# A change to a kernel

A Trainium2 kernel in raw Bass. Each change is traced through the code before it is run; then its result is given, and at the end why.

## The inputs

The reference program's inputs, by name, type and shape:

~~~text
x: float32 [3125, 256]
src: int32 [50000]
dst: int32 [50000]
L0_gnn_W1: float32 [256, 256]
L0_gnn_a1_src: float32 [4, 64]
L0_gnn_a1_dst: float32 [4, 64]
L0_gnn_b1: float32 [256]
L0_gnn_ln_g: float32 [256]
L0_gnn_ln_b: float32 [256]
L0_gnn_W2: float32 [256, 256]
L0_gnn_a2_src: float32 [1, 256]
L0_gnn_a2_dst: float32 [1, 256]
L0_gnn_b2: float32 [256]
L0_mix_ln1_g: float32 [256]
L0_mix_ln1_b: float32 [256]
L0_mix_Wx: float32 [256, 256]
L0_mix_bx: float32 [256]
L0_mix_Wq: float32 [32, 4]
L0_mix_Wk: float32 [32, 4]
L0_mix_Wv: float32 [32, 32]
L0_mix_Wo: float32 [256, 256]
L0_mix_bo: float32 [256]
L0_mix_ln2_g: float32 [256]
L0_mix_ln2_b: float32 [256]
L0_mix_W1: float32 [256, 1024]
L0_mix_b1: float32 [1024]
L0_mix_W2: float32 [1024, 256]
L0_mix_b2: float32 [256]
L0_ffn_Wg: float32 [256, 8]
L0_ffn_bg: float32 [8]
L0_ffn_bias: float32 [8]
L0_ffn_W1: float32 [8, 256, 512]
L0_ffn_b1: float32 [8, 512]
L0_ffn_W2: float32 [8, 512, 256]
L0_ffn_b2: float32 [8, 256]
~~~

## The kernel

This version passes the check below. Parts that the changes do not touch are left out, as marked.

~~~python
from contextlib import ExitStack, contextmanager
import concourse.bass as bass
from concourse import mybir
F32 = mybir.dt.float32
I32 = mybir.dt.int32
U32 = mybir.dt.uint32
ALU = mybir.AluOpType
ACT = mybir.ActivationFunctionType
AX = mybir.AxisListType
P = 128
N, C, E = 3125, 256, 50000
NT = -(-N // P)
NP = NT * P
LAST = N - (NT - 1) * P
LOOPS = 625
CC = C // P
HEADS1, HID = 4, C // 4
MH, DH, KR = 8, 32, 4
FF = 4 * C
FM = FF // P
EX, ED = 8, 512
# ... lines 22 to 24 left out
HALF = 4
EC = -(-E // (P * 2 * HALF)) * 2 * HALF
BATCH = 4
TILES = -(-(E // P + NT) // (2 * BATCH)) * 2 * BATCH
NB = TILES // BATCH
DEPTH = 4
# ... lines 31 to 36 left out
def blocks_of(nc, engine, k, b):
    _, found = nc.values_load_multi_w_load_instructions(
# ... lines 39 to 41 left out
class Steps:
    def __init__(self, eng, sem):
        self.eng, self.sem, self.n, self.turn = eng, sem, 0, None
    def did(self, ins):
        ins.then_inc(self.sem, 1)
# ... lines 47 to 52 stand in the diff
    @contextmanager
    def loop(self, count, per):
        n0 = self.n
        with self.eng.Fori(0, count) as i:
            self.turn, self.per = i, per
            yield i
            assert self.n - n0 == per, (self.n - n0, per)
        self.n, self.turn = n0 + per * count, None
def build(nc, a, out):
    with ExitStack() as top:
# ... lines 63 to 66 left out
        def sems(stack):
            taken = []
            def sem(name):
# ... lines 70 to 114 left out
def node_phase(nc, a, k, alloc, sems, sorted_edges, table1, mixed):
    with ExitStack() as st:
        sb, sem = alloc(st), sems(st)
        ident, ones, below = k["ident"], k["ones"], k["below"]
        dst_raw, src_raw = sb("dst_raw", [P, EC], I32), sb("src_raw", [P, EC], I32)
# ... lines 120 to 130 stand in the diff
        scratch = sb("pool_scratch", [1, 1])
        xn = sb("xn", [P, NT, C])
        halves, gap, mv = sb("halves", [P, NT, 6]), sb("gap", [P, NT]), sb("mv", [P, NT, 2])
        std, rstd = sb("std", [P, NT]), sb("rstd", [P, NT])
        hn, xcur = sb("hn", [P, C]), sb("xcur", [P, C])
# ... lines 136 to 138 left out
        xnT, hnT, xmT = (sb(n, [P, CC, P]) for n in ("xnT", "hnT", "xmT"))
        wx, wo = sb("wx", [P, CC, C]), sb("wo", [P, CC, C])
# ... lines 141 to 147 stand in the diff
        qm = sb("qm", [P, NT, MH])
        QK = MH * KR
        kT, qT = sb("kT", [QK, NP]), sb("qT", [QK, NP])
        kmax = sb("kmax", [QK, 1])
        qcur, kcur, qTcur = sb("qcur", [P, QK]), sb("kcur", [QK, P]), sb("qTcur", [QK, P])
# ... lines 153 to 157 left out
        ko = sb("ko", [QK, C])
# ... lines 159 to 162 left out
        def pt(name, shape):
            return st.enter_context(nc.psum_tensor(name, shape, F32))
        ps_a, ps_b, ps_c, ps_d = (pt(f"ps_{n}", [P, 512]) for n in "abcd")
# ... lines 166 to 173 left out
        counted, prefixed, slots_set = sem("counted"), sem("prefixed"), sem("slots_set")
        pool_copied, scattered = sem("pool_copied"), [sem(f"scattered{j}") for j in range(2 * HALF)]
        w_set, var_set, std_set = sem("w_set"), sem("var_set"), sem("std_set")
        hn_set, xcur_set, turned = sem("hn_set"), sem("xcur_set"), sem("turned")
# ... lines 178 to 183 left out
        qTcur_set, attn_done, fx_set = sem("qTcur_set"), sem("attn_done"), sem("fx_set")
# ... lines 185 to 188 left out
        with nc.Block() as block:
            @block.sync
            def _(sp):
                sp.wait_ge(edges_pad, 2)
                for name, dst in (("dst", dst_raw), ("src", src_raw)):
                    sp.dma_start(dst[0:P - 1, :], a[name][0:full].rearrange("(p e) -> p e", e=EC)).then_inc(edges_in, 16)
# ... lines 195 to 199 left out
                sp.dma_start(xn[0:LAST, NT - 1, :], a["x"][(NT - 1) * P:N, :]).then_inc(x_in, 16)
# ... lines 201 to 204 left out
                n = 0
                for dst, src in ((gat_w[:, :, 0:C], chunks(a["L0_gnn_W1"])),
# ... lines 207 to 213 stand in the diff
                for j, name in enumerate(("a1_src", "a1_dst", "a2_src", "a2_dst")):
                    sp.dma_start(a_row[:, j, :],
                                 a["L0_gnn_" + name].rearrange("h c -> (h c)").partition_broadcast(P)).then_inc(w_in, 16)
# ... lines 217 to 228 left out
                sp.sem_inc(tab_out, 16)
                with sp.Fori(0, NT) as t:
                    sp.wait_ge(row_set, t + 1)
                    sp.dma_start(table1[bass.ds(t * P, P), :], tabrow[:]).then_inc(tab_out, 16)
                sp.sem_inc(mix_out, 16)
                with sp.Fori(0, NT) as t:
                    sp.wait_ge(mix_set, t + 2)
                    sp.dma_start(mixed[bass.ds(t * P, P), :], mixrow[:]).then_inc(mix_out, 16)
# ... lines 237 to 239 left out
            def _(pool):
# ... lines 241 to 243 left out
                own.link(pool.memset(ones[:], 1.0))
                own.did(pool.affine_select(out=ident[:], in_=ones[:], compare_op=ALU.is_equal, fill=0.0, base=0,
# ... lines 246 to 252 stand in the diff
                own.did(pool.affine_select(out=k["loops"][:], in_=ones[:, 0:NT], compare_op=ALU.is_ge, fill=0.0,
                                           base=LOOPS - 1, pattern=[[-P, NT]], channel_multiplier=-1))
                own.link(pool.memset(headmask[:], 1.0))
                hm = headmask[:].rearrange("q (h d) -> q h d", d=DH)
                own.link(pool.affine_select(out=hm, in_=hm, compare_op=ALU.is_ge, fill=0.0, base=0,
                                            pattern=[[-KR, MH], [0, DH]], channel_multiplier=1))
                own.link(pool.affine_select(out=hm, in_=hm, compare_op=ALU.is_ge, fill=0.0, base=KR - 1,
                                            pattern=[[KR, MH], [0, DH]], channel_multiplier=-1))
# ... lines 261 to 284 left out
            def _(dve):
# ... lines 286 to 289 left out
                dve.memset(xn[:, NT - 1, :], 0.0).then_inc(zeroed, 1)
# ... lines 291 to 298 left out
                dve.wait_ge(consts, 11)
                own.did(dve.tensor_copy(pair[:, :, 0], src_raw[:]))
# ... lines 301 to 310 stand in the diff
                link(dve.tensor_copy(tl_i[:], tl[:]))
                link(dve.tensor_scalar(tl_i[:], tl_i[:], 7, None, ALU.arith_shift_right))
# ... lines 313 to 325 stand in the diff
                for layer, w, heads in ((0, gat_w, HEADS1), (1, k["gat2_w"], 1)):
                    for side in range(2):
                        for c in range(CC):
                            link(dve.tensor_tensor(prod[:], w[:, c, 0:C], a_row[:, 2 * layer + side, :], ALU.mult))
                            link(dve.tensor_reduce(w[:, c, C + side * heads:C + (side + 1) * heads],
                                                   prod[:].rearrange("p (h d) -> p h d", h=heads), AX.X, ALU.add))
                dve.sem_inc(w_set, 1)
# ... lines 333 to 336 left out
                def normed(dst, t):
                    return dve.tensor_scalar(dst, tile_of(xn, t), mv[:, bass.ds(t, 1), 0:1].rearrange("p o c -> p (o c)"),
                                             rstd[:, bass.ds(t, 1)], ALU.subtract, ALU.mult)
# ... lines 340 to 381 left out
                dve.tensor_tensor(q[:], q[:], qm[:].unsqueeze(3).to_broadcast([P, NT, MH, KR]), ALU.subtract).then_inc(q_set, 1)
                link(dve.tensor_reduce(kmax[:], kT[:, 0:N], AX.X, ALU.max))
                dve.tensor_scalar(kmax[:], kmax[:], -1.0, None, ALU.mult).then_inc(kmax_set, 1)
                dve.wait_ge(qexp_set, 1)
# ... lines 386 to 391 stand in the diff
                    dve.wait_ge(qk_turned, t + 2)
                    dve.wait_ge(kv_done, t + 1)
                    copy(qT[:, bass.ds(t * P, P)], ps_a[0:QK, 0:P]).then_inc(qT_set, 1)
                    dve.tensor_copy(ek[:], ps_b[:, 0:QK]).then_inc(qT_set, 1)
                dve.wait_ge(kv_done, NT + 2)
                link(dve.reciprocal(kvr[:], ps_c[0:QK, C:C + 1]))
                dve.scalar_tensor_tensor(kv[:], ps_c[0:QK, 0:C], kvr[:, 0:1], headmask[:], ALU.mult, ALU.mult).then_inc(kv_set, 1)
                dve.wait_ge(kv_turned, 1)
# ... lines 400 to 405 stand in the diff
                dve.wait_ge(fx_set, NT + 1)
                moments(dve, own, xn, halves, gap, mv)
                root(3)
                def fn_of(t):
                    dve.wait_ge(fn_turned, t + 1)
                    normed(hn[:], t).then_inc(fn_set, 1)
                def fnT_of(t):
                    dve.wait_ge(fn_turned, t + 2)
                    for c in range(CC):
                        dve.tensor_scalar(hnT[:, c, :], ps_a[:, c * P:(c + 1) * P], bias_cols[:, 3, c:c + 1],
                                          bias_cols[:, 4, c:c + 1], ALU.mult, ALU.add).then_inc(fnT_set, 1)
                def mix_of(t):
                    dve.wait_ge(m_done, t + 3)
                    dve.wait_ge(mix_out, 16 * (t + 1))
                    dve.tensor_tensor(mixrow[:], ps_d[:, 0:C], tile_of(xn, t), ALU.add).then_inc(mix_set, 1)
# ... lines 421 to 432 left out
            def _(act):
# ... lines 434 to 494 left out
            def _(pe):
# ... lines 496 to 503 left out
                def turn(t):
                    pe.wait_ge(hn_set, t + 1)
                    pe.wait_ge(xcur_set, t + 1)
                    for c in range(CC):
                        pe.transpose(ps_a[:, c * P:(c + 1) * P], xcur[:, c * P:(c + 1) * P], ident[:])
                    for c in range(CC):
                        last = pe.transpose(ps_b[:, c * P:(c + 1) * P], hn[:, c * P:(c + 1) * P], ident[:])
                    last.then_inc(turned, 1)
# ... lines 512 to 559 left out
                for c in range(CC):
                    last = pe.matmul(ps_b[0:QK, 0:C], kvT[:, c, :], wo[:, c, :], start=c == 0, stop=c == CC - 1)
                last.then_inc(ko_done, 1)
                pe.wait_ge(ko_set, 1)
                pe.sem_inc(fx_set, 1)
                pe.sem_inc(attn_done, 1)
# ... lines 566 to 573 stand in the diff
                    pe.wait_ge(fnT_set, 2 * t + 2)
                    for c in range(CC):
                        last = pe.transpose(ps_a[:, c * P:(c + 1) * P], hn[:, c * P:(c + 1) * P], ident[:])
# ... lines 577 to 611 left out
def edge_tables(nc, k, alloc, sems, sorted_edges, dst_row, src_row):
    with ExitStack() as st:
        sb, sem = alloc(st), sems(st)
# ... lines 615 to 619 left out
        rows_in, own_s, rows_set, turned = sem("rows_in"), sem("tables_own"), sem("rows_set"), sem("tables_turned")
        rows_out = sem("rows_out")
        with nc.Block() as block:
            @block.sync
            def _(sp):
                sp.dma_start(rows[:].rearrange("t c p w -> t c (p w)"),
                             sorted_edges.rearrange("(c t p) w -> t c (p w)", c=4, p=P)).then_inc(rows_in, 16)
                sp.wait_ge(rows_set, 1)
                sp.dma_start(dst_row.rearrange("(c t p) -> t c p", c=4, p=P), dst_lo[:]).then_inc(rows_out, 16)
                sp.dma_start(src_row.rearrange("(c t p) -> t c p", c=4, p=P), src_lo[:]).then_inc(rows_out, 16)
                sp.wait_ge(rows_out, 32)
            @block.vector
            def _(dve):
# ... lines 633 to 635 left out
                src, dst = rows[:, :, :, 0], rows[:, :, :, 1]
# ... lines 637 to 656 left out
            def _(pe):
                pe.wait_ge(rows_set, 1)
                for j, t in enumerate((src_f, dst_lo, src_hi, block_f)):
                    for c in range(4):
                        last = pe.transpose(ps[j][:, c * TR:(c + 1) * TR], t[:, c, :], k["ident"][0:TR, 0:TR])
                    last.then_inc(turned, 1)
def segment_max(nc, layer, H, k, es, ed, top_e, em, alloc, sems, src_row):
    with ExitStack() as st:
        sb, sem = alloc(st), sems(st)
        def s(name):
            return sem(f"{name}_{layer}")
# ... lines 668 to 670 left out
        src_b = sb("src_b", [P, 2, BATCH * P])
        pick_lo = sb("pick_lo", [P, 2, BATCH * P])
        pick_hi = sb("pick_hi", [P, 2, BATCH, NT])
        picked = sb("picked", [P, BATCH, NT, H])
# ... lines 675 to 681 stand in the diff
        own_s, low_set, low_turned, low_spread = s("max_own"), s("low_set"), s("low_turned"), s("low_spread")
        src_in = [s(f"src_in{y}") for y in range(2)]
        picks_set, fetched, fetch_read = s("picks_set"), s("fetched"), s("fetch_read")
        es_set, dst_set, spread_set, turned, best_set = s("es_set"), s("dst_set"), s("spread_set"), s("spread_turned"), s("best_set")
        picks_free = s("picks_free")
        src_rows = src_row.rearrange("(b n) -> b n", n=BATCH * P)
        with nc.Block() as block:
            @block.sync
            def _(sp):
                def fetch(i, y):
                    b = i * 2 + y
                    sp.wait_ge(picks_free, b + 1)
                    sp.dma_start(src_b[:, y, :], src_rows[bass.ds(b, 1), :].to_broadcast([P, BATCH * P])).then_inc(src_in[y], 16)
                with sp.Fori(0, NB // 2) as i:
                    fetch(i, 0)
                    fetch(i, 1)
                fetch(NB // 2, 0)
            @block.vector
            def _(dve):
# ... lines 701 to 704 left out
                dve.sem_inc(low_set, 1)
                dve.wait_ge(low_turned, 1)
                dve.tensor_reduce(low_row[:], ps_f[0][0:1, 0:P], AX.X, ALU.min).then_inc(low_set, 1)
                dve.wait_ge(low_spread, 1)
# ... lines 709 to 730 stand in the diff
                        if j > 0:
                            at = top_e[:, bass.ds(blocks[j - 1], 1), :].rearrange("p o h -> p (o h)")
                            dve.wait_ge(best_set, BATCH * (b + 2) + j)
                            own.settle()
# ... lines 735 to 781 stand in the diff
                pe.wait_ge(low_set, 1)
                for j in range(BATCH):
                    pe.matmul(ps_v[:, j, 0:H * P], zeros[:, 0:P], zeros[:, 0:H * P], start=True, stop=True).then_inc(turned, 1)
                pe.transpose(ps_f[0][0:1, 0:P], low[:], k["ident"][:]).then_inc(low_turned, 1)
                pe.wait_ge(low_set, 2)
                pe.matmul(ps_f[1][:, 0:1], k["ones"][0:1, :], low_row[:], start=True, stop=True).then_inc(low_spread, 1)
                pe.sem_inc(fetched, 2)
                def fetch(i, y):
                    b = i * 2 + y
                    pe.wait_ge(picks_set, b + 1)
                    pe.wait_ge(fetch_read, b + 1)
                    for j in range(BATCH):
                        last = pe.matmul(ps_f[y][:, j * NT * H:(j + 1) * NT * H], pick_lo[:, y, j * P:(j + 1) * P],
                                         raised[:].rearrange("p t h -> p (t h)"), start=True, stop=True)
                    last.then_inc(fetched, 1)
# ... lines 797 to 806 stand in the diff
                            last = pe.transpose(ps_v[:, j, h * P:(h + 1) * P], spread[:, y, j, h, :], k["ident"][:])
                        last.then_inc(turned, 1)
                fetch(0, 0)
                with pe.Fori(0, NB // 2) as i:
                    step(i, 0)
                    step(i, 1)
def weighted_sum(nc, layer, H, k, em, es, acc, wself, table, alloc, sems, dst_row):
    with ExitStack() as st:
        sb, sem = alloc(st), sems(st)
        def s(name):
            return sem(f"{name}_{layer}")
# ... lines 818 to 822 left out
        to_dst = sb("to_dst", [P, DEPTH, BATCH, P])
# ... lines 824 to 826 left out
        scratch = sb("pool_scratch_h", [1, 1])
# ... lines 828 to 833 left out
        copied, onehots, fetched, ed_read = s("copied"), s("onehots"), s("ed_fetched"), s("ed_read")
# ... lines 835 to 837 left out
        with nc.Block() as block:
            @block.sync
            def _(sp):
                def fetch(i, y):
                    b = i * 2 + y
                    sp.wait_ge(onehots, b + 1)
                    sp.dma_start(dst_b[:, y, :], dst_rows[bass.ds(b, 1), :].to_broadcast([P, BATCH * P])).then_inc(dst_in[y], 16)
                with sp.Fori(0, NB // 2) as i:
                    fetch(i, 0)
                    fetch(i, 1)
                fetch(NB // 2, 0)
            @block.gpsimd
            def _(pool):
                pool.memset(scratch[:], 0.0)
                def gather(i, y):
                    b = i * DEPTH + y
                    pool.wait_ge(summed, BATCH * (b + 1))
                    pool.tensor_copy(cur[:, y, :], k["src_col"][:, bass.ds(b * BATCH, BATCH)]).then_inc(copied, 1)
                    pool.wait_ge(copied, b + 1)
                    pool.tensor_tensor(scratch[:], k["ones"][0:1, 0:1], k["ones"][0:1, 0:1], ALU.add)
                    for j in range(BATCH):
                        pool.indirect_dma_start(rows[:, y, j, :], None, table,
                                                bass.IndirectOffsetOnAxis(cur[:, y, j:j + 1], 0)).then_inc(gathered[y][j], 16)
                with pool.Fori(0, NB // DEPTH) as i:
                    for y in range(DEPTH):
                        gather(i, y)
            @block.vector
            def _(dve):
# ... lines 866 to 881 left out
                    dve.tensor_scalar(to_dst[:, y4, j, :], k["iota_row"][:], k["dst_col"][:, bass.ds(b * BATCH + j, 1)],
                                      None, ALU.is_equal).then_inc(to_dst_set, 1)
# ... lines 884 to 887 left out
                        dve.tensor_scalar(to_edge[:, y, :], dst_b[:, y, :], k["iota_col"][:, 0:1], None, ALU.is_equal).then_inc(onehots, 1)
# ... lines 889 to 896 left out
                def step(i, y4):
# ... lines 898 to 932 left out
            def _(act):
                act.wait_ge(self_set, 1)
                act.activation(wself[:], tself[:], ACT.Exp).then_inc(self_exp, 1)
                with act.Fori(0, NB // DEPTH) as i:
                    for y in range(DEPTH):
                        b = i * DEPTH + y
                        act.wait_ge(logit_set, b + 1)
                        act.activation(rows[:, y, :, C:W], leaky[:, y % 2], ACT.Exp).then_inc(w_set, 1)
                        act.wait_ge(w_set, b + 1)
                        for j in range(BY_ACT):
                            for h in range(H):
                                msg = rows[:, y, j, h * (C // H):(h + 1) * (C // H)]
                                act.activation(msg, msg, ACT.Copy, scale=rows[:, y, j, C + h:C + h + 1]).then_inc(act_msg, 1)
            @block.tensor
            def _(pe):
# ... lines 948 to 961 left out
                def step(i, y4):
# ... lines 963 to 976 left out
def tile_of(t3, t):
    return t3[:, bass.ds(t, 1), :].rearrange("p o c -> p (o c)")
def aggregate(dve, own, H, h1, acc, wself, bias_b):
    link = own.link
# ... lines 981 to 1000 left out
def between_layers(nc, a, k, acc, wself, alloc, sems, table2):
    with ExitStack() as st:
        sb, sem = alloc(st), sems(st)
        h1, gat_w = k["h1"], k["gat2_w"]
        bias_b, hn = sb("gnn_b1_b", [P, C]), sb("on", [P, C])
# ... lines 1006 to 1011 left out
        ps_t = st.enter_context(nc.psum_tensor("ps_t", [P, 512], F32))
        ps_h = st.enter_context(nc.psum_tensor("ps_h", [P, 512], F32))
        b_in, own_s, var_set, std_set, on_set = (sem(n) for n in ("mid_in", "mid_own", "mid_var", "mid_std", "on_set"))
        turned, rT_set, h_done, row_set, h_out, row_out = (sem(n) for n in ("mid_turned", "rT_set", "mid_h", "row2_set", "h2_out", "row2_out"))
        with nc.Block() as block:
            @block.sync
            def _(sp):
                sp.dma_start(bias_b[:], a["L0_gnn_b1"].partition_broadcast(P)).then_inc(b_in, 16)
                with nc.allow_non_contiguous_dma(reason="a bias of a few hundred values, one a partition"):
                    sp.dma_start(g_col[:], a["L0_gnn_ln_g"].rearrange("(c p) -> p c", p=P)).then_inc(b_in, 16)
                    sp.dma_start(b_col[:], a["L0_gnn_ln_b"].rearrange("(c p) -> p c", p=P)).then_inc(b_in, 16)
                sp.sem_inc(row_out, 16)
                with sp.Fori(0, NT) as t:
                    sp.wait_ge(row_set, t + 1)
                    sp.dma_start(table2[bass.ds(t * P, P), :], tabrow[:]).then_inc(row_out, 16)
                sp.wait_ge(row_out, 16 * (NT + 1))
            @block.vector
            def _(dve):
                own = Steps(dve, own_s)
                link = own.link
                link(dve.tensor_tensor(rden[:], acc[:, :, C:C + HEADS1], wself[:], ALU.add))
                link(dve.tensor_scalar(rden[:], rden[:], 1e-30, None, ALU.max))
                link(dve.reciprocal(rden[:], rden[:]))
                dve.wait_ge(b_in, 48)
                aggregate(dve, own, HEADS1, h1, acc, (wself, rden), bias_b)
                moments(dve, own, h1, halves, gap, mv)
                dve.tensor_scalar(rstd[:], mv[:, :, 1], EPS, None, ALU.add).then_inc(var_set, 1)
                dve.wait_ge(std_set, 1)
                link(dve.reciprocal(rstd[:], std[:]))
                with own.loop(NT, 0) as t:
                    dve.wait_ge(turned, t + 1)
                    dve.tensor_scalar(hn[:], tile_of(h1, t), mv[:, bass.ds(t, 1), 0:1].rearrange("p o c -> p (o c)"),
                                      rstd[:, bass.ds(t, 1)], ALU.subtract, ALU.mult).then_inc(on_set, 1)
            @block.scalar
            def _(act):
# ... lines 1047 to 1050 left out
                with act.Fori(0, NT) as t:
                    act.wait_ge(turned, t + 2)
                    for c in range(CC):
                        act.activation(rT[:, c, :], ps_t[:, c * P:(c + 1) * P], ACT.Relu, bias=b_col[:, c:c + 1],
                                       scale=g_col[:, c:c + 1]).then_inc(rT_set, 1)
# ... lines 1056 to 1062 left out
            def _(pe):
                pe.sem_inc(turned, 1)
                with pe.Fori(0, NT) as t:
                    pe.wait_ge(on_set, t + 1)
                    for c in range(CC):
                        last = pe.transpose(ps_t[:, c * P:(c + 1) * P], hn[:, c * P:(c + 1) * P], k["ident"][:])
                    last.then_inc(turned, 1)
                    pe.wait_ge(rT_set, 2 * t + 2)
                    pe.wait_ge(h_out, 3 * t + 3)
                    for c in range(CC):
                        last = pe.matmul(ps_h[:, 0:C + 2], rT[:, c, :], gat_w[:, c, :], start=c == 0, stop=c == CC - 1)
                    last.then_inc(h_done, 1)
def experts(nc, a, k, acc, wself, alloc, sems, mixed, out):
    with ExitStack() as st:
        sb, sem = alloc(st), sems(st)
        r = k["h1"]
        bias_b, hn = sb("gnn_b2_b", [P, C]), sb("rn", [P, C])
# ... lines 1080 to 1083 left out
        assert NT % GROUP == 0 and NT // GROUP % 2 == 1
        add = sb("add", [P, 2, 2, GROUP, C])
        w1, w2 = sb("ffn_w1", [P, EX * CC, ED]), sb("ffn_w2", [P, EX * FE, C])
# ... lines 1087 to 1093 stand in the diff
        c_cur, cT = sb("c_cur", [P, EX]), sb("cT", [EX, P])
        hT = sb("hT", [P, 2, FE, P])
        xT = acc[:].rearrange("p t c -> p (t c)")[:, 0:CC * NP].rearrange("p (c n) -> p c n", c=CC)
# ... lines 1097 to 1102 stand in the diff
                 "w2_done", "added", "stored", "used", "xT_all")
        S = {n: sem("ffn_" + n) for n in names}
        add_in = [sem(f"ffn_add_in{y}") for y in range(2)]
        comb = lg2
        with nc.Block() as block:
            @block.sync
            def _(sp):
                sp.dma_start(bias_b[:], a["L0_gnn_b2"].partition_broadcast(P)).then_inc(S["small_in"], 16)
                sp.dma_start(wg[:], a["L0_ffn_Wg"].rearrange("(c p) n -> p c n", p=P)).then_inc(S["small_in"], 16)
                sp.dma_start(gate_rows[:, 0, :], a["L0_ffn_bg"].rearrange("(o n) -> o n", o=1)).then_inc(S["small_in"], 16)
                sp.dma_start(gate_rows[:, 1, :], a["L0_ffn_bias"].rearrange("(o n) -> o n", o=1)).then_inc(S["small_in"], 16)
# ... lines 1114 to 1132 left out
            def _(dve):
                own = Steps(dve, S["own"])
# ... lines 1135 to 1140 left out
                for gr in range(NT // GROUP):
# ... lines 1142 to 1150 left out
                    dve.sem_inc(S["used"], 1)
# ... lines 1152 to 1154 left out
                link(dve.reciprocal(rstd[:], std[:]))
                def normed(t):
# ... lines 1157 to 1171 stand in the diff
                def largest(src, value, onehot):
                    link(dve.tensor_reduce(value[:], src[:], AX.X, ALU.max))
                    link(dve.tensor_tensor(eq[:], src[:], wide(value), ALU.is_equal))
                    link(dve.tensor_scalar(eq[:], eq[:], -float(EX), float(EX), ALU.mult, ALU.add))
# ... lines 1176 to 1191 left out
                with own.loop(NT, 0) as t:
# ... lines 1193 to 1196 left out
                    dve.tensor_scalar(c_cur[:], tile_of(comb, t), 1.0, None, ALU.mult).then_inc(S["c_set"], 1)
                    for e in range(EX):
                        if e == 3:
                            dve.wait_ge(S["c_turned"], t + 2)
                            dve.tensor_copy(cT[:], ps_c[0:EX, 0:P]).then_inc(S["cT_set"], 1)
                        if e == 5:
                            dve.wait_ge(S["bias_done"], t + 1)
                            add_to(e)
                            dve.tensor_tensor(at, at, ps_t[:, 0:C], ALU.add).then_inc(S["added"], 1)
                        dve.wait_ge(S["w2_done"], EX * t + e + 3)
                        add_to(e + (e >= 5))
                        dve.scalar_tensor_tensor(at, ps_y[e % 2][:, 0:C], comb[:, bass.ds(t, 1), e:e + 1].rearrange("p o c -> p (o c)"),
                                                 at, ALU.mult, ALU.add).then_inc(S["added"], 1)
            @block.scalar
            def _(act):
                act.dma_start(w1[:], a["L0_ffn_W1"].rearrange("e (c p) n -> p (e c) n", p=P)).then_inc(S["w_in"], 16)
# ... lines 1213 to 1224 stand in the diff
                act.wait_ge(S["small_in"], 16 * (5 + EX))
                with act.Fori(0, NT) as t:
                    for e in range(EX):
                        act.wait_ge(S["w1_done"], EX * t + e + 1)
                        act.wait_ge(S["w2_done"], EX * t + e + 1)
                        for f in range(FE):
                            act.activation(hT[:, e % 2, f, :], ps_h[e % 2][:, f * P:(f + 1) * P], ACT.Relu,
                                           bias=b1_col[:, e * FE + f:e * FE + f + 1]).then_inc(S["h_set"], 1)
            @block.tensor
# ... lines 1234 to 1255 stand in the diff
                def up(t, e):
                    pe.wait_ge(S["h_set"], FE * (EX * t + e) + FE)
# ... lines 1258 to 1262 left out
                def tile(t, ends):
                    for e in range(EX):
# ... lines 1265 to 1268 left out
                        if e == 1:
                            pe.wait_ge(S["c_set"], t + 1)
                            pe.transpose(ps_c[0:EX, 0:P], c_cur[:], k["ident"][:]).then_inc(S["c_turned"], 1)
# ... lines 1272 to 1302 left out
~~~

## The check

Each version is built for the chip and then run in the instruction-level simulator with its race detector on. The run must end, and the outputs must be finite and agree with the reference within bounds. A version can fail by a data race, a semaphore race, a deadlock, NaN or inf, wrong values, a read of memory that it has not written, or a refusal by the build. The simulator fills memory that was never written with NaN and refuses most reads of bytes that still belong to an earlier tile. The race detector takes semaphore waits and drains, with what follows from them, as order. Queue order serves between TensorE's matmuls and transposes, except in the row-tile case below; on another engine it does not order a compute instruction's write after an earlier compute instruction's read, whatever the distance. It also counts as data races, when nothing orders them, two engines on one PSUM bank and 32-partition quadrant, reads included; two matmuls from different row tiles of one tiling mode into one bank and quadrant; and two Pool instructions in which different Q7 cores both read or both write the same 16 partitions, the cores being counted from each operand's start partition. A wait on an engine's compute instruction covers its earlier compute instructions. Most reads of SBUF or PSUM bytes last written under another tensor's name are refused, padding included.

## Change 1, to the kernel above

~~~diff
--- before.py
+++ after.py
@@ -47,6 +47,9 @@
         self.n += 1
     def settle(self):
         self.eng.wait_ge(self.sem, self.n if self.turn is None else self.turn * self.per + self.n)
+    def settle_but(self, last):
+        n = self.n - last
+        self.eng.wait_ge(self.sem, n if self.turn is None else self.turn * self.per + n)
     def link(self, ins):
         self.did(ins)
         self.settle()
@@ -120,11 +123,14 @@
         fill = sb("fill", [P, TT, 2], I32)
         pair = sb("pair", [P, EC, 2], I32)
         blk_i = sb("blk_i", [P, EC], I32)
-        blk, mask, rank, slot = (sb(n, [P, EC]) for n in ("blk", "mask", "rank", "slot"))
+        SORTED = 5
+        assert NT % SORTED == 0
+        blk, slot = sb("blk", [P, EC]), sb("slot", [P, EC])
+        mask, rank = sb("mask", [P, SORTED, EC]), sb("rank", [P, SORTED, EC])
         slot_i = sb("slot_i", [P, EC], I32)
         ones_e = sb("ones_e", [P, EC])
-        bnum = sb("bnum", [P, NT + 1])
-        cnt, off, tl = sb("cnt", [P, NT]), sb("off", [P, NT]), sb("tl", [P, NT])
+        bnum = sb("bnum", [P, NT + 3])
+        cnt, off, tl = sb("cnt", [P, NT]), sb("off", [P, NT + 3]), sb("tl", [P, NT])
         tl_i = sb("tl_i", [P, NT], I32)
         cur_slot = sb("cur_slot", [P, 2, HALF], I32)
         cur_pair = sb("cur_pair", [P, 2, HALF, 2], I32)
@@ -141,7 +147,7 @@
         wq, wk, wv = sb("wq", [P, CC, MH * KR]), sb("wk", [P, CC, MH * KR]), sb("wv", [P, CC, C])
         bias_cols = sb("bias_cols", [P, 5, CC])
         b1_col = sb("mix_b1_col", [P, FM])
-        bo_row, b2_row = sb("bo_row", [1, C]), sb("mix_b2_row", [1, C])
+        bo_b, b2_row = sb("bo_b", [P, C]), sb("mix_b2_row", [1, C])
         w1, w2 = sb("mix_w1", [P, CC, FF]), sb("mix_w2", [P, FM, C])
         v1 = sb("v1", [P, NT, C + 1])
         q = sb("q", [P, NT, MH, KR])
@@ -207,7 +213,7 @@
                                  (k["gat2_w"][:, :, 0:C], chunks(a["L0_gnn_W2"])),
                                  (wx[:], chunks(a["L0_mix_Wx"])), (wo[:], chunks(a["L0_mix_Wo"])),
                                  (w1[:], chunks(a["L0_mix_W1"])), (w2[:], chunks(a["L0_mix_W2"])),
-                                 (bo_row[:], a["L0_mix_bo"].rearrange("(o n) -> o n", o=1)),
+                                 (bo_b[:], a["L0_mix_bo"].partition_broadcast(P)),
                                  (b2_row[:], a["L0_mix_b2"].rearrange("(o n) -> o n", o=1))):
                     sp.dma_start(dst, src).then_inc(w_in, 16)
                     n += 1
@@ -246,7 +252,7 @@
                                            pattern=[[-1, P]], channel_multiplier=1))
                 own.did(pool.affine_select(out=below[:], in_=ones[:], compare_op=ALU.is_gt, fill=0.0, base=0,
                                            pattern=[[1, P]], channel_multiplier=-1))
-                for out_, pattern, step in ((k["iota_row"], [[1, P]], 0), (k["iota_col"], [[1, 1]], 1), (bnum, [[1, NT + 1]], 0)):
+                for out_, pattern, step in ((k["iota_row"], [[1, P]], 0), (k["iota_col"], [[1, 1]], 1), (bnum, [[1, NT + 3]], 0)):
                     own.did(pool.iota(out_[:], pattern, base=0, channel_multiplier=step,
                                       allow_small_or_imprecise_dtypes=True))
                 own.did(pool.memset(scratch[:], 0.0))
@@ -301,10 +307,17 @@
                 own.did(dve.tensor_copy(pair[:, :, 1], dst_raw[:]))
                 link(dve.tensor_scalar(blk_i[:], dst_raw[:], 7, None, ALU.arith_shift_right))
                 link(dve.tensor_copy(blk[:], blk_i[:]))
-                with own.loop(NT, 1) as b:
-                    link(dve.tensor_scalar(mask[:], blk[:], bnum[:, bass.ds(b, 1)], None, ALU.is_equal, ALU.add,
-                                           accum_out=cnt[:, bass.ds(b, 1)]))
-                dve.tensor_copy(off[:], cnt[:]).then_inc(counted, 1)
+                for y in range(SORTED):
+                    own.did(dve.memset(mask[:, y, :], 0.0))
+                with own.loop(NT // SORTED, SORTED) as i:
+                    for y in range(SORTED):
+                        b = i * SORTED + y
+                        own.settle_but(SORTED - 1)
+                        own.did(dve.tensor_scalar(mask[:, y, :], blk[:], bnum[:, bass.ds(b, 1)], None, ALU.is_equal, ALU.add,
+                                                  accum_out=cnt[:, bass.ds(b, 1)]))
+                own.settle()
+                link(dve.memset(off[:], 0.0))
+                dve.sem_inc(counted, 1)
                 dve.wait_ge(prefixed, 2)
                 link(dve.tensor_copy(tl_i[:], ps_a[:, 0:NT]))
                 link(dve.tensor_scalar(tl[:], tl_i[:], float(P - 1), None, ALU.add))
@@ -313,13 +326,34 @@
                 link(dve.tensor_copy(tl[:], tl_i[:]))
                 link(dve.tensor_tensor_scan(cnt[:], ones_e[:, 0:NT], tl[:], 0.0, ALU.mult, ALU.add))
                 link(dve.tensor_tensor(cnt[:], cnt[:], tl[:], ALU.subtract))
-                link(dve.scalar_tensor_tensor(off[:], cnt[:], float(P), ps_b[:, 0:NT], ALU.mult, ALU.add))
+                link(dve.scalar_tensor_tensor(off[:, 0:NT], cnt[:], float(P), ps_b[:, 0:NT], ALU.mult, ALU.add))
                 link(dve.tensor_scalar(slot[:], blk[:], float(NT), FAR, ALU.is_equal, ALU.mult))
-                with own.loop(NT, 4) as b:
-                    link(dve.tensor_scalar(mask[:], blk[:], bnum[:, bass.ds(b, 1)], None, ALU.is_equal))
-                    link(dve.tensor_tensor_scan(rank[:], ones_e[:], mask[:], off[:, bass.ds(b, 1)], ALU.mult, ALU.add))
-                    link(dve.tensor_tensor(rank[:], rank[:], mask[:], ALU.mult))
-                    link(dve.tensor_tensor(slot[:], slot[:], rank[:], ALU.add))
+                def mark(b, y):
+                    own.did(dve.tensor_scalar(mask[:, y, :], blk[:], bnum[:, bass.ds(b, 1)], None, ALU.is_equal))
+                def count(b, y):
+                    own.did(dve.tensor_tensor_scan(rank[:, y, :], ones_e[:], mask[:, y, :], off[:, bass.ds(b, 1)], ALU.mult, ALU.add))
+                def keep(y):
+                    own.did(dve.tensor_tensor(rank[:, y, :], rank[:, y, :], mask[:, y, :], ALU.mult))
+                for b in range(3):
+                    mark(b, b)
+                own.settle()
+                for b in range(2):
+                    count(b, b)
+                own.settle()
+                keep(0)
+                own.settle()
+                with own.loop(NT // SORTED, 4 * SORTED) as i:
+                    for y in range(SORTED):
+                        b = i * SORTED + y
+                        own.settle_but(2)
+                        own.did(dve.tensor_tensor(slot[:], slot[:], rank[:, y, :], ALU.add))
+                        own.settle_but(2)
+                        keep((y + 1) % SORTED)
+                        own.settle_but(2)
+                        count(b + 2, (y + 2) % SORTED)
+                        own.settle_but(2)
+                        mark(b + 3, (y + 3) % SORTED)
+                own.settle()
                 link(dve.tensor_scalar(slot[:], slot[:], -1.0, None, ALU.add))
                 dve.tensor_copy(slot_i[:], slot[:]).then_inc(slots_set, 1)
                 dve.wait_ge(w_in, 16 * loads)
@@ -386,6 +420,7 @@
                 link(dve.tensor_reduce(qm[:], q[:], AX.X, ALU.add))
                 link(dve.reciprocal(qm[:], qm[:]))
                 link(dve.tensor_tensor(q[:], q[:], qm[:].unsqueeze(3).to_broadcast([P, NT, MH, KR]), ALU.mult))
+                own.did(dve.tensor_tensor(xn[:], xn[:], bo_b[:].unsqueeze(1).to_broadcast([P, NT, C]), ALU.add))
                 dve.wait_ge(kexp_set, 1)
                 dve.memset(kT[:, N:NP], 0.0).then_inc(qsoft_set, 1)
                 with own.loop(NT, 0) as t:
@@ -400,6 +435,7 @@
                 dve.tensor_copy(kvT[:].rearrange("p c q -> p (c q)"), ps_a[:, 0:CC * QK]).then_inc(kvT_set, 1)
                 dve.wait_ge(ko_done, 1)
                 dve.tensor_copy(ko[:], ps_b[0:QK, 0:C]).then_inc(ko_set, 1)
+                own.settle()
                 with dve.Fori(0, NT) as t:
                     dve.wait_ge(attn_done, t + 2)
                     dve.tensor_tensor(tile_of(xn, t), ps_d[:, 0:C], tile_of(xn, t), ALU.add).then_inc(fx_set, 1)
@@ -566,8 +602,7 @@
                 with pe.Fori(0, NT) as t:
                     pe.wait_ge(qTcur_set, t + 1)
                     pe.wait_ge(fx_set, t + 1)
-                    pe.matmul(ps_d[:, 0:C], qTcur[:], ko[:], start=True, stop=False)
-                    pe.matmul(ps_d[:, 0:C], ones[0:1, :], bo_row[:], start=False, stop=True).then_inc(attn_done, 1)
+                    pe.matmul(ps_d[:, 0:C], qTcur[:], ko[:], start=True, stop=True).then_inc(attn_done, 1)
                 pe.wait_ge(fx_set, NT + 1)
                 def turn_fn(t):
                     pe.wait_ge(fn_set, t + 1)
@@ -675,7 +710,7 @@
         es_e = sb("es_e", [P, 2, BATCH, H])
         spread = sb("spread", [P, 2, BATCH, H, P])
         best = sb("best", [P, BATCH, H])
-        is_dst = sb("is_dst", [P, 2, BATCH, P if H > 1 else 1])
+        is_dst = sb("is_dst", [P, 2, BATCH, P])
         iota_row, iota_col = k["iota_row"], k["iota_col"]
         ps_f = [st.enter_context(nc.psum_tensor(f"ps_f{y}_{layer}", [P, 512], F32)) for y in range(2)]
         ps_v = st.enter_context(nc.psum_tensor(f"ps_v_{layer}", [P, BATCH, 512], F32))
@@ -709,22 +744,12 @@
                 link(dve.tensor_scalar(floor_[:], ps_f[1][:, 0:1], -1.0, None, ALU.add))
                 link(dve.tensor_scalar(raised[:], es[:], floor_[:, 0:1], None, ALU.subtract))
                 link(dve.tensor_tensor(top_e[:], raised[:], k["loops"][:].unsqueeze(2).to_broadcast([P, NT, H]), ALU.mult))
-                dve.sem_inc(picks_free, 2)
                 dve.sem_inc(fetch_read, 2)
                 dve.sem_inc(best_set, BATCH)
-                def picks(i, y):
-                    b = i * 2 + y
-                    dve.wait_ge(src_in[y], (i + 1) * 16)
-                    dve.wait_ge(fetched, b + 1)
-                    dve.tensor_scalar(pick_lo[:, y, :], src_b[:, y, :], iota_col[:, 0:1], None, ALU.is_equal).then_inc(picks_free, 1)
-                    dve.tensor_tensor(pick_hi[:, y], iota_row[:, 0:NT].unsqueeze(1).to_broadcast([P, BATCH, NT]),
-                                      k["hi_col"][:, bass.ds(b * BATCH, BATCH)].unsqueeze(2).to_broadcast([P, BATCH, NT]),
-                                      ALU.is_equal).then_inc(picks_set, 1)
-                def fold(b, between):
+                def fold(b):
                     blocks = blocks_of(nc, mybir.EngineType.DVE, k, b)
                     for j in range(BATCH + 1):
                         if j < BATCH:
-                            between(j)
                             dve.wait_ge(turned, BATCH * (b + 2) + j + 1)
                             dve.tensor_reduce(best[:, j, :], ps_v[:, j, 0:H * P].rearrange("p (h e) -> p h e", h=H), AX.X,
                                               ALU.max).then_inc(best_set, 1)
@@ -735,47 +760,58 @@
                             own.did(dve.tensor_tensor(at, at, best[:, j - 1, :], ALU.max))
                 def step(i, y):
                     b = i * 2 + y
-                    picks(*((i, 1) if y == 0 else (i + 1, 0)))
                     dve.wait_ge(fetched, b + 3)
                     dve.wait_ge(picks_set, b + 1)
                     dve.tensor_tensor(picked[:], ps_f[y][:, 0:BATCH * NT * H].rearrange("p (k t h) -> p k t h", k=BATCH, h=H),
                                       pick_hi[:, y].unsqueeze(3).to_broadcast([P, BATCH, NT, H]), ALU.mult).then_inc(fetch_read, 1)
                     dve.wait_ge(fetch_read, b + 3)
                     dve.tensor_reduce(es_e[:, y], picked[:].rearrange("p k t h -> p k h t"), AX.X, ALU.add).then_inc(es_set, 1)
-                    dve.wait_ge(turned, BATCH * (b + 1))
-                    def to_dst(j):
-                        dst = k["dst_col"][:, bass.ds(b * BATCH + j, 1)]
-                        if H == 1:
-                            dve.wait_ge(es_set, b + 1)
-                            last = dve.tensor_scalar(spread[:, y, j, 0, :], iota_row[:], dst, es_e[:, y, j, 0:1],
-                                                     ALU.is_equal, ALU.mult)
-                        else:
-                            last = dve.tensor_scalar(is_dst[:, y, j, :], iota_row[:], dst, None, ALU.is_equal)
-                        last.then_inc(dst_set, 1)
-                    fold(b - 1, to_dst)
-                picks(0, 0)
+                    fold(b - 1)
                 with own.loop(NB // 2, 2 * BATCH) as i:
                     step(i, 0)
                     step(i, 1)
-                fold(NB - 1, lambda j: None)
+                fold(NB - 1)
                 own.settle()
                 m = em[:, :, H:2 * H]
                 link(dve.tensor_copy(em[:, :, 0:H], ed[:]))
                 link(dve.scalar_tensor_tensor(top_e[:], top_e[:], floor_[:, 0:1], ed[:], ALU.add, ALU.add))
                 link(dve.scalar_tensor_tensor(m, top_e[:], SLOPE, top_e[:], ALU.mult, ALU.max))
-            if H > 1:
-                @block.scalar
-                def _(act):
-                    with act.Fori(0, NB // 2) as i:
-                        for y in range(2):
-                            b = i * 2 + y
-                            act.wait_ge(turned, BATCH * (b + 1))
-                            act.wait_ge(es_set, b + 1)
-                            for j in range(BATCH):
-                                act.wait_ge(dst_set, BATCH * b + j + 1)
-                                for h in range(H):
-                                    act.activation(spread[:, y, j, h, :], is_dst[:, y, j, :], ACT.Copy,
-                                                   scale=es_e[:, y, j, h:h + 1]).then_inc(spread_set, 1)
+            @block.gpsimd
+            def _(pool):
+                pool.sem_inc(picks_free, 2)
+                def picks(i, y):
+                    b = i * 2 + y
+                    pool.wait_ge(src_in[y], (i + 1) * 16)
+                    pool.wait_ge(fetched, b + 1)
+                    pool.tensor_scalar(pick_lo[:, y, :], src_b[:, y, :], iota_col[:, 0:1], None, ALU.is_equal).then_inc(picks_free, 1)
+                    pool.wait_ge(fetch_read, b + 1)
+                    pool.tensor_tensor(pick_hi[:, y], iota_row[:, 0:NT].unsqueeze(1).to_broadcast([P, BATCH, NT]),
+                                       k["hi_col"][:, bass.ds(b * BATCH, BATCH)].unsqueeze(2).to_broadcast([P, BATCH, NT]),
+                                       ALU.is_equal).then_inc(picks_set, 1)
+                def to_dst(i, y):
+                    b = i * 2 + y
+                    pool.wait_ge(turned, BATCH * (b + 1))
+                    for j in range(BATCH):
+                        pool.tensor_scalar(is_dst[:, y, j, :], iota_row[:], k["dst_col"][:, bass.ds(b * BATCH + j, 1)],
+                                           None, ALU.is_equal).then_inc(dst_set, 1)
+                picks(0, 0)
+                with pool.Fori(0, NB // 2) as i:
+                    picks(i, 1)
+                    to_dst(i, 0)
+                    picks(i + 1, 0)
+                    to_dst(i, 1)
+            @block.scalar
+            def _(act):
+                with act.Fori(0, NB // 2) as i:
+                    for y in range(2):
+                        b = i * 2 + y
+                        act.wait_ge(turned, BATCH * (b + 1))
+                        act.wait_ge(es_set, b + 1)
+                        for j in range(BATCH):
+                            act.wait_ge(dst_set, BATCH * b + j + 1)
+                            for h in range(H):
+                                act.activation(spread[:, y, j, h, :], is_dst[:, y, j, :], ACT.Copy,
+                                               scale=es_e[:, y, j, h:h + 1]).then_inc(spread_set, 1)
             @block.tensor
             def _(pe):
                 pe.sem_inc(turned, BATCH)
@@ -797,10 +833,7 @@
                 def step(i, y):
                     b = i * 2 + y
                     fetch(*((i, 1) if y == 0 else (i + 1, 0)))
-                    if H == 1:
-                        pe.wait_ge(dst_set, BATCH * (b + 1))
-                    else:
-                        pe.wait_ge(spread_set, BATCH * H * (b + 1))
+                    pe.wait_ge(spread_set, BATCH * H * (b + 1))
                     for j in range(BATCH):
                         pe.wait_ge(best_set, BATCH * (b + 1) + j + 1)
                         for h in range(H):
@@ -1087,7 +1120,7 @@
         b1_col, b2 = sb("ffn_b1_col", [P, EX * FE]), sb("ffn_b2", [EX, C])
         wg = sb("wg", [P, CC, EX])
         gate_rows = sb("gate_rows", [1, 2, EX])
-        xT_cur = sb("xT_cur", [P, CC, P])
+        xT_cur = sb("xT_cur", [P, 2, CC, P])
         lg, lg2 = sb("lg", [P, NT, EX]), sb("lg2", [P, NT, EX])
         eq, first, second, place = (sb(n, [P, NT, EX]) for n in ("eq", "first", "second", "place"))
         v0, v1, w0, w1_ = (sb(n, [P, NT]) for n in ("v0", "v1", "w0", "w1_"))
@@ -1097,6 +1130,7 @@
         ps_t = st.enter_context(nc.psum_tensor("ps_xt", [P, 512], F32))
         ps_c = st.enter_context(nc.psum_tensor("ps_cb", [P, 512], F32))
         ps_h = [st.enter_context(nc.psum_tensor(f"ps_eh{y}", [P, 512], F32)) for y in range(2)]
+        ps_turn, ps_lg = (ps_t, ps_h[0]), (ps_c, ps_h[1])
         ps_y = [st.enter_context(nc.psum_tensor(f"ps_ey{y}", [P, 512], F32)) for y in range(2)]
         names = ("small_in", "w_in", "own", "var", "std", "rn_set", "turned", "xT_set", "lg_done", "lg_set",
                  "gap_set", "gap_exp", "comb_set", "c_set", "c_turned", "cT_set", "bias_done", "w1_done", "h_set",
@@ -1157,15 +1191,19 @@
                     dve.wait_ge(S["turned"], t + 1)
                     dve.tensor_scalar(hn[:], tile_of(r, t), mv[:, bass.ds(t, 1), 0:1].rearrange("p o c -> p (o c)"),
                                       rstd[:, bass.ds(t, 1)], ALU.subtract, ALU.mult).then_inc(S["rn_set"], 1)
-                def logits(t):
+                def logits(t, y):
                     dve.wait_ge(S["lg_done"], t + 1)
-                    dve.tensor_scalar(tile_of(lg, t), ps_c[:, 0:EX], 1.0, None, ALU.mult).then_inc(S["lg_set"], 1)
+                    dve.tensor_scalar(tile_of(lg, t), ps_lg[y][:, 0:EX], 1.0, None, ALU.mult).then_inc(S["lg_set"], 1)
                 normed(0)
-                with dve.Fori(0, NT - 1) as t:
-                    normed(t + 1)
-                    logits(t)
-                logits(NT - 1)
-                dve.wait_ge(S["lg_set"], NT + 1)
+                normed(1)
+                with dve.Fori(0, (NT - 3) // 2) as i:
+                    for y in range(2):
+                        normed(i * 2 + y + 2)
+                        logits(i * 2 + y, y)
+                normed(NT - 1)
+                for t in range(NT - 3, NT):
+                    logits(t, t % 2)
+                dve.wait_ge(S["lg_set"], NT + 2)
                 def wide(v):
                     return v[:].unsqueeze(2).to_broadcast([P, NT, EX])
                 number = k["iota_row"][:, 0:EX].unsqueeze(1).to_broadcast([P, NT, EX])
@@ -1213,12 +1251,17 @@
                 act.dma_start(w2[:], a["L0_ffn_W2"].rearrange("e (f p) n -> p (e f) n", p=P)).then_inc(S["w_in"], 16)
                 act.wait_ge(S["var"], 1)
                 act.activation(std[:], rstd[:], ACT.Sqrt).then_inc(S["std"], 1)
-                act.sem_inc(S["xT_all"], 1)
-                with act.Fori(0, NT) as t:
+                act.sem_inc(S["xT_all"], 2)
+                def leave(t, y):
                     act.wait_ge(S["turned"], t + 2)
-                    act.activation(xT_cur[:].rearrange("p c n -> p (c n)"), ps_t[:, 0:C], ACT.Copy).then_inc(S["xT_set"], 1)
-                    act.activation(xT[:, :, bass.ds(t * P, P)], ps_t[:, 0:C].rearrange("p (c n) -> p c n", c=CC),
+                    act.wait_ge(S["lg_set"], t + 1)
+                    act.activation(xT_cur[:, y].rearrange("p c n -> p (c n)"), ps_turn[y][:, 0:C], ACT.Copy).then_inc(S["xT_set"], 1)
+                    act.activation(xT[:, :, bass.ds(t * P, P)], ps_turn[y][:, 0:C].rearrange("p (c n) -> p c n", c=CC),
                                    ACT.Copy).then_inc(S["xT_all"], 1)
+                with act.Fori(0, NT // 2) as i:
+                    leave(i * 2, 0)
+                    leave(i * 2 + 1, 1)
+                leave(NT - 1, 0)
                 act.wait_ge(S["gap_set"], 1)
                 act.activation(w1_[:], v1[:], ACT.Exp).then_inc(S["gap_exp"], 1)
                 act.sem_inc(S["h_set"], 2 * FE)
@@ -1234,22 +1277,29 @@
             def _(pe):
                 pe.wait_ge(S["small_in"], 16 * (5 + EX))
                 pe.sem_inc(S["turned"], 1)
-                pe.sem_inc(S["lg_set"], 1)
-                with pe.Fori(0, NT) as t:
+                pe.sem_inc(S["lg_set"], 2)
+                def turn(t, y):
                     pe.wait_ge(S["rn_set"], t + 1)
                     pe.wait_ge(S["xT_all"], t + 1)
                     for c in range(CC):
-                        last = pe.transpose(ps_t[:, c * P:(c + 1) * P], hn[:, c * P:(c + 1) * P], k["ident"][:])
+                        last = pe.transpose(ps_turn[y][:, c * P:(c + 1) * P], hn[:, c * P:(c + 1) * P], k["ident"][:])
                     last.then_inc(S["turned"], 1)
+                def gate(t, y):
                     pe.wait_ge(S["xT_set"], t + 1)
                     pe.wait_ge(S["lg_set"], t + 1)
                     for c in range(CC):
-                        pe.matmul(ps_c[:, 0:EX], xT_cur[:, c, :], wg[:, c, :], start=c == 0, stop=False)
+                        pe.matmul(ps_lg[y][:, 0:EX], xT_cur[:, y, c, :], wg[:, c, :], start=c == 0, stop=False)
                     for j in range(2):
-                        last = pe.matmul(ps_c[:, 0:EX], k["ones"][0:1, :], gate_rows[:, j, :], start=False, stop=j == 1)
+                        last = pe.matmul(ps_lg[y][:, 0:EX], k["ones"][0:1, :], gate_rows[:, j, :], start=False, stop=j == 1)
                     last.then_inc(S["lg_done"], 1)
+                turn(0, 0)
+                with pe.Fori(0, NT // 2) as i:
+                    for y in range(2):
+                        turn(i * 2 + y + 1, 1 - y)
+                        gate(i * 2 + y, y)
+                gate(NT - 1, 0)
                 pe.wait_ge(S["comb_set"], 1)
-                pe.wait_ge(S["xT_all"], NT + 1)
+                pe.wait_ge(S["xT_all"], NT + 2)
                 pe.wait_ge(S["w_in"], 32)
                 pe.sem_inc(S["c_turned"], 1)
                 pe.sem_inc(S["w2_done"], 2)
~~~

### Trace

1. Hunks in order.
- `settle_but(last)`: waits on the own semaphore, `last` short of the count.
- `mask`, `rank` become [P,5,EC]; `bnum` gains two columns and `off` three; `bo_row` becomes `bo_b` [P,C], loaded by partition broadcast.
- The `bnum` iota is widened.
- The counting loop is unrolled by 5; `off` is cleared instead of copied; `counted` comes from `sem_inc`.
- The slot loop is a four-stage pipeline (mark, count, keep, add).
- `bo_b` is added into `xn`; a settle is added; the bias matmul into `ps_d` is dropped.
- segment_max: `picks` and `to_dst` move to Pool; the ACT spread serves both H; `is_dst` is full width.
- experts: `xT_cur`, transpose banks (`ps_t`, `ps_h[0]`) and logit banks (`ps_c`, `ps_h[1]`) are doubled; `lg_set` and `xT_all` start at 2.

2. `settle_but`. Inside a loop it waits for `turn * per + n - last`. All `own` increments come from DVE instructions, and the Trainium skill's PSUM page calls VectorE's queue strict FIFO, so a count short by two names every instruction but the last two.

3. Counting loop, NT=25, EC=392. Five memsets are counted, then each mark waits for all but the last 4, so the writer of `mask[y]` five back is complete: at i=0,y=0 the memset of slot 0; at i=2,y=3 the mark of i=1,y=3. `cnt` columns are distinct. Then `own.settle()`, a linked memset of `off`, and `sem_inc`.

4. Is the PE's prefix operand `cnt` or `off`? The PE lines after `counted` are left out. If `cnt`, the settle before `sem_inc` orders its writes, and `cnt` is rewritten only after `prefixed` ≥ 2. If `off`, zeros and a 28-column width would break it. The printed text does not decide this; it stays a residual risk.

5. Slot pipeline. Prologue: marks 0,1,2, settle, counts 0,1, settle, keep 0, settle. One trip is A(b), K(b+1), C(b+2), M(b+3), each waiting for all but two.
- A(b): the pending pair is C(b+1), M(b+2); K(b) and A(b-1) are done.
- K(b+1): pending M(b+2), A(b); C(b+1) is done.
- C(b+2): pending A(b), K(b+1); M(b+2) is done. Its rank slot was last read by A(b-3), done.
- M(b+3): pending K(b+1), C(b+2); its mask slot was last read by K(b-2), done.

The first trip begins settled. Slots are distinct modulo 5.

6. Ends of that loop. At b=24 count reads `off` column 26 and mark reads `bnum` column 27; both have 28 columns, and `off` 25..27 were cleared. Mark 25 catches padding edges, but keep(25) is never added to `slot`. Per trip 5·4=20 increments match `per`. The settle after the loop precedes the final -1. Closed.

7. Space. `mask` and `rank` grow by 8·392·4 = 12544 bytes a partition in the node phase; `is_dst` for H=1 by about 4 KiB, `xT_cur` by 1 KiB. Many allocations are left out, so no total can be formed.

8. Bias. `bo_b` is loaded within the counted `w_in` group, and DVE waits `w_in` for `16 * loads` before its weight products. Who else may still read `xn` at the add? `turn(t)` needs `hn_set` and `xcur_set` for every tile before the transposes that feed projections, and the add follows reductions over all of `q`, which needs every tile. The residual add comes after `own.settle()`. The matmul into `ps_d` now has start and stop both True, so no accumulation is left open. Padding rows get the bias as before. Both operands start at partition 0. Closed.

9. Pool `picks(b)`. `fetched` starts at 2 and fetch(b) takes it to b+3; `wait_ge(fetched, b + 1)` means fetch(b-2) has finished with `pick_lo[y]`. `fetch_read` starts at 2; `wait_ge(fetch_read, b + 1)` means DVE's `picked`(b-2) has finished with `pick_hi[y]`. DVE and PE wait `picks_set` ≥ b+1, from the later Pool instruction, which covers `pick_lo`. `src_b[y]` is refilled only after `picks_free` ≥ b+1, so for b=2 after pick 0. All operands are SBUF, start at partition 0, and no Pool instruction reads a previous one's output. Can `picks_free` be met out of order? Its start of 2 is from Pool itself before any pick, and the first pick needs the DMA that waits for it.

10. `to_dst(b)` on Pool waits `turned` ≥ 4(b+1). `turned` starts at 4+4=8 and step b takes it to 4(b+3), so step b-2 is done, and with it ACT's reads of `is_dst[y]`. ACT waits `es_set` and `dst_set`. `es_e[y]` at b is rewritten after fold(b-2), whose last wait 4(b+1) covers the same step. `picked` at b is rewritten after fold(b-2) in the previous step; its `best_set` waits name reduces issued after `es_e`'s reduce. The removed DVE waits therefore leave nothing open.

11. Cycle? Pool runs P0, then P1, D0, P2, D1. P1 needs counts 2 and 2, the initial values; D0 needs 4. PE step 0 does fetch(1), then spread(0) through ACT. P2 needs fetch(0) and `picked`(0), neither of which needs D1. Generally D(b) follows P(b+1), which needs fetch(b-1), `picked`(b-1) and SP's load of its `src_b`, itself behind P(b-1). At the end P(NB) matches SP's extra fetch and PE's extra fetch. No cycle.

12. Experts. `turn(t)` waits `xT_all` ≥ t+1 with start 2, so leave(t-2) has emptied `ps_turn[y]`. `gate(t)` waits `lg_set` ≥ t+1 with start 2, so logits(t-2) has emptied `ps_lg[y]`. `leave(t)` waits the same `lg_set`, so gate(t-2) has read `xT_cur[y]`. `hn` is rewritten after `turned` ≥ t+1, meaning turn(t-1) is complete. Parities: turn(2i+y+1, 1-y) is the tile parity; gate, leave and logits agree.

13. Trips. DVE: normed 0,1; the loop of 11 gives normed 2..23 and logits 0..21; then normed 24, logits 22..24. PE: turn 0, loop of 12 gives turn 1..24 and gate 0..23, then gate 24. ACT: leave 0..23, then 24. Order at the start: turn 0, turn 1 after normed 1, gate 0, turn 2 after leave 0 and normed 2, gate 1, turn 3 after logits 0. Nothing circular. Finals: `lg_set` 27 and `xT_all` 27 match the NT+2 waits.

14. Bank reuse. `ps_h` is used by the expert matmuls after `comb_set` and `xT_all` ≥ 27, which cover DVE's and ACT's reads. Neighbouring tiles use different banks, and the waits of step 12 keep PE's writes for tile t from ACT's and DVE's reads of tile t-2 in the same bank. The initial `lg_set` from PE precedes any DVE increment, since logits needs gate.

15. Weighing. Every printed hazard closes. The riskiest new access is Pool's write of `pick_hi` against DVE's read, closed by `pool.wait_ge(fetch_read, b + 1)`. What remains unseen is the prefix operand of step 4 and the node-phase space of step 7. The forecast is a pass.

Verdict before the run: it passes the check (chance of passing: 72 in 100).

### Result

The version was refused by the build.

~~~text
AssertionError: tensor_tensor on nc.gpsimd: is_equal with in0 dt.float32, in1 dt.float32 and out dt.float32 has no Pool-engine datapath: with a floating-point out the Pool engine runs only pow, or add, subtract and mult on floating-point inputs (neuron-cc: NCC_IBIR766 "the Pool engine only supports pow/add/subtract/mult for float TensorTensor", or NCC_IXCG966 / NCC_IXCG083 when in0 is a 32- or 64-bit integer); use nc.vector.tensor_tensor
  line 106, in build: segment_max(nc, 1, HEADS1, k, k["es1"], k["ed1"], top_e, em, alloc, sems, src_row)
  line 779, in segment_max: @block.gpsimd
  line 797, in _: picks(0, 0)
  line 788, in picks: pool.tensor_tensor(pick_hi[:, y], iota_row[:, 0:NT].unsqueeze(1).to_broadcast([P, BATCH, NT]),
~~~

## Trying a fix

The message refuses `pool.tensor_tensor(pick_hi[:, y], ...)` in `picks(0, 0)`: with float32 in0, in1 and out, Pool runs only pow, add, subtract and mult for a two-tensor operation, and `ALU.is_equal` is none of these. Change 1 set this off by moving `picks` from DVE to Pool; step 9 traced its waits, not the operation. The `pick_lo` line just above uses `is_equal` in `pool.tensor_scalar` with a per-partition column and was accepted. Each of the BATCH blocks of `pick_hi` likewise compares `iota_row[:, 0:NT]` with one column of `hi_col`, so four `tensor_scalar` calls give the same values and leave the work on Pool. `picks_set` must still rise once a batch, on the last call. `to_dst` already has this form; the other printed Pool `tensor_tensor` is an add.

~~~diff
--- before.py
+++ after.py
@@ -786,7 +786,8 @@
                     pool.tensor_scalar(pick_lo[:, y, :], src_b[:, y, :], iota_col[:, 0:1], None, ALU.is_equal).then_inc(picks_free, 1)
                     pool.wait_ge(fetch_read, b + 1)
-                    pool.tensor_tensor(pick_hi[:, y], iota_row[:, 0:NT].unsqueeze(1).to_broadcast([P, BATCH, NT]),
-                                       k["hi_col"][:, bass.ds(b * BATCH, BATCH)].unsqueeze(2).to_broadcast([P, BATCH, NT]),
-                                       ALU.is_equal).then_inc(picks_set, 1)
+                    for j in range(BATCH):
+                        last = pool.tensor_scalar(pick_hi[:, y, j, :], iota_row[:, 0:NT],
+                                                  k["hi_col"][:, bass.ds(b * BATCH + j, 1)], None, ALU.is_equal)
+                    last.then_inc(picks_set, 1)
                 def to_dst(i, y):
                     b = i * 2 + y
~~~

The four calls write all of `pick_hi[:, y]` from the columns the refused call read, behind the same `fetch_read` wait, and the increment on the last covers the earlier ones and `pick_lo`. All counts stay, and no memory is added. The build stopped inside the first `segment_max`, so the H=1 layer's space, the experts phase and every run-time order are still untested. The node phase was built, which eases step 7. A pass is likely. Chance of passing: 80 in 100.

The patched version passed the check.

The run confirms the repair for the check, in build and simulator; the patched version was not run on a chip. It cures the fault: the same one-hot is made on Pool in an accepted form, with every wait and count kept. It gives up only the single instruction, now four a batch. That the node phase was built and the H=1 call comes later was a guess at left-out lines. No other printed place needs mending.

## Why change 1 failed

The rule that decides the case comes from the message: with a floating-point output, a Pool `tensor_tensor` on floating-point inputs may be a power, a sum, a difference or a product, and a comparison is none of these. Before the change the same comparison was issued as `dve.tensor_tensor`, so the rule for Pool did not apply. The `tensor_scalar` form of the comparison is not bound by it, as the patched version's passing build shows.

On a chip. The build refuses this version, so no program exists and nothing reaches a chip.

The trace in hindsight. Step 9 went wrong. It says of the new Pool instructions "All operands are SBUF, start at partition 0", and so checked memory, partitions and semaphores, but not whether Pool has the operation for those dtypes. The printed code gave a reason to ask: the only other Pool `tensor_tensor` printed, in `weighted_sum`, uses `ALU.add`, and the other printed `is_equal` of two tensors, in `largest`, is on `dve`. The Trainium skill's GPSIMD page likewise takes add as its `TENSOR_TENSOR` example.

Step 15 named the write of `pick_hi` as the riskiest new access, the right instruction, but asked only about its order. The waits traced for it in step 9 hold: the patched version keeps them and passes.

Step 12 says gate(t-2) has read `xT_cur[y]` by the wait on `lg_set` ≥ t+1; that holds because logits(t-2) itself waits for `lg_done`, a link the step left out.

To carry over. When a change moves an elementwise instruction from Vector to Pool, check the operation and its dtypes against what Pool runs, before tracing its semaphores: a float `tensor_tensor` there may be pow, add, subtract or mult, and not a comparison.
